# A change to a kernel

A Trainium2 kernel in raw Bass for eight cores. Each change is traced through the code before it is run; then its result is given, and at the end why.

## The inputs

From the reference program:

~~~python
kernel_name = 'mk_conv_seq_d1_conv_nchw256_8d740e'
_drawn_inputs = setup_inputs
def setup_inputs(seed: int = 0):
    np.random.seed(seed)
    _w = jnp.asarray
    def _rec_inputs():
        import jax
        import jax.numpy as jnp
        _gk = jax.random.key(seed)
        x = -0.0002091 + 1 * jax.random.normal(jax.random.fold_in(_gk, 1), (32, 256, 56, 56), jnp.float32)
        return x
    x = _rec_inputs()
    def _L0_conv_setup():
        import jax, jax.numpy as jnp
        import numpy as np
        B, C, H, W = (32, 256, 56, 56)
        WS = 7
        NH = 4
        DH = 64
        CMID = 256
        EPS = 1e-05
        def _depthwise(x, w):
            return jax.lax.conv_general_dilated(x, w, window_strides=(1, 1), padding='SAME', feature_group_count=x.shape[1], dimension_numbers=('NCHW', 'OIHW', 'NCHW'))
        key = jax.random.key(seed)
        ks = jax.random.split(key, 12)
        return {'x': jax.random.normal(ks[0], (B, C, H, W), jnp.float32), 'bn_gamma': jnp.ones((C,), jnp.float32), 'bn_beta': jnp.zeros((C,), jnp.float32), 'bn_mean': jnp.zeros((C,), jnp.float32), 'bn_var': jnp.ones((C,), jnp.float32), 'w_qk': jax.random.normal(ks[1], (2 * C, C), jnp.float32) * 0.05, 'w_v': jax.random.normal(ks[2], (CMID, C), jnp.float32) * 0.05, 'w_conv3': jax.random.normal(ks[3], (CMID, 1, 3, 3), jnp.float32) * 0.1, 'w_conv5': jax.random.normal(ks[4], (CMID, 1, 5, 5), jnp.float32) * 0.1, 'w_conv7': jax.random.normal(ks[5], (CMID, 1, 7, 7), jnp.float32) * 0.1, 'attn_w': jax.random.uniform(ks[6], (1, CMID, 1, 1), jnp.float32), 'c3_w': jax.random.uniform(ks[7], (1, CMID, 1, 1), jnp.float32), 'c5_w': jax.random.uniform(ks[8], (1, CMID, 1, 1), jnp.float32), 'c7_w': jax.random.uniform(ks[9], (1, CMID, 1, 1), jnp.float32), 'w_proj': jax.random.normal(ks[10], (C, CMID), jnp.float32) * 0.05}
    _L0_conv_all = _L0_conv_setup()
    _L0_conv_in = {k: v for k, v in _L0_conv_all.items() if k in ('bn_gamma', 'bn_beta', 'bn_mean', 'bn_var', 'w_qk', 'w_v', 'w_conv3', 'w_conv5', 'w_conv7', 'attn_w', 'c3_w', 'c5_w', 'c7_w', 'w_proj', )}
    del _L0_conv_all
    return {
        "x": x,
        "L0_conv_bn_gamma": _L0_conv_in["bn_gamma"],
        "L0_conv_bn_beta": _L0_conv_in["bn_beta"],
        "L0_conv_bn_mean": _L0_conv_in["bn_mean"],
        "L0_conv_bn_var": _L0_conv_in["bn_var"],
        "L0_conv_w_qk": _L0_conv_in["w_qk"],
        "L0_conv_w_v": _L0_conv_in["w_v"],
        "L0_conv_w_conv3": _L0_conv_in["w_conv3"],
        "L0_conv_w_conv5": _L0_conv_in["w_conv5"],
        "L0_conv_w_conv7": _L0_conv_in["w_conv7"],
        "L0_conv_attn_w": _L0_conv_in["attn_w"],
        "L0_conv_c3_w": _L0_conv_in["c3_w"],
        "L0_conv_c5_w": _L0_conv_in["c5_w"],
        "L0_conv_c7_w": _L0_conv_in["c7_w"],
        "L0_conv_w_proj": _L0_conv_in["w_proj"],
    }
def setup_inputs(seed=0):
    import zlib
    import numpy as np
    out = dict(_drawn_inputs(seed))
    spreads = {'L0_conv_bn_gamma': (1.0, 0.2),
     'L0_conv_bn_beta': (0.0, 0.1),
     'L0_conv_bn_mean': (0.0, 0.1),
     'L0_conv_bn_var': (1.0, 0.2)}
    factors = {}
    for name, (base, spread) in spreads.items():
        noise = np.random.default_rng([zlib.crc32(name.encode()), seed]).standard_normal(out[name].shape)
        drawn = base * np.exp(spread * noise) if base else spread * noise
        out[name] = jnp.asarray(drawn.astype(out[name].dtype))
    for name, factor in factors.items():
        out[name] = (out[name] * factor).astype(out[name].dtype)
    return out
~~~

## The kernel

This version passes the check below. Parts that the changes do not touch are left out, as marked.

~~~python
from contextlib import ExitStack
import concourse.bass as bass
from concourse import mybir
ALU = mybir.AluOpType
ACT = mybir.ActivationFunctionType
F32 = mybir.dt.float32
F16 = mybir.dt.float16
AX_X = mybir.AxisListType.X
NCORES = 8
P = 128
WS = 7
T = WS * WS
DH = 64
EPS = 1e-5
def window_attention_block(nc, x, w_qk_t, w_v_t, w_proj_t, bn, attn_w, conv7, conv5, conv3, conv_w, out):
    B, C, HW = x.shape
    H = W = 56
    N1, N2 = H // WS, W // WS
    KC = C // P
    ROW = N2 * T
    PAD = ROW + DH - T
    PAIRS = N2 // 2
    CP = P
    T2 = 2 * T
    BANK = 512
    WB = BANK // P
    NW = N1 * N2
    CB = BANK // NW
    CSTEPS = CP // (2 * CB)
    YW = 4
    SCALE = float(DH) ** -0.5
    G2 = 13
    UP = 64.0
# ... lines 34 to 39 stand in the diff
    with ctx:
        def sb(name, shape, dt=F32):
            return ctx.enter_context(nc.sbuf_tensor(name, shape, dt))
        def sem(name):
# ... lines 44 to 65 stand in the diff
        rs = sb("rs", [P, 2, N2])
        wqk = sb("wqk", [P, 2, KC, 2 * C], F16)
        wv = sb("wv", [P, 2, KC, 2, CP], F16)
        wp = sb("wp", [P, 2, 2, C], F16)
        ident = sb("ident", [P, P])
        zero = sb("zero", [P, 1])
        bnp = sb("bnp", [P, 4, KC])
        bna = sb("bna", [P, 5, KC])
        consts = sb("consts", [P, 2, KC])
# ... lines 75 to 84 stand in the diff
        weff_flat = xc_flat[0:T, NS:NS + NF].rearrange("p (u c) -> p u c", u=2)
        weff = xc_flat[0:T, NS:NS + NF].rearrange("p (u o e d) -> p u o e d", u=2, o=KC, e=2)
        stage, used = O[:].rearrange("p e r t -> p (e r t)"), [0]
# ... lines 88 to 90 left out
        NQ, NV = KC * 2 * C, KC * 2 * CP
        w_in = staged(NQ + NV + 2 * C)
# ... lines 93 to 101 left out
        pads_zero = sem("pads_zero")
# ... lines 103 to 112 left out
        taps_zero = sem("taps_cleared")
# ... lines 114 to 117 left out
        taps_hi = sem("taps_hi")
        taps_lo = sem("taps_lo")
# ... lines 120 to 125 left out
        x_loaded = sem("x_loaded")
        stored = sem("stored")
        xf_ready = sem("xf_ready")
        xn_hi = sem("xn_hi")
        xn_lo = sem("xn_lo")
# ... lines 131 to 137 stand in the diff
        s_done = sem("s_done")
        max_ready = sem("max_ready")
        s_read = sem("s_read")
        exp_ready = sem("exp_ready")
        sum_ready = sem("sum_ready")
        rec_ready = sem("rec_ready")
        p_ready = sem("p_ready")
# ... lines 145 to 151 stand in the diff
        conv_read = sem("conv_read")
        conv_read_b = sem("conv_second_read")
        ct_done = sem("ct_done")
# ... lines 155 to 159 left out
        res_done = sem("res_done")
        R1, R2, R4 = N1, 2 * N1, 4 * N1
# ... lines 162 to 170 left out
        PIECES = 8
        def piece(t, c):
            n = HW * KC // PIECES
            kc, at = divmod(c * n, HW)
            return t[:, kc, at:at + n]
        def pixels(t, r):
            v = t.rearrange("p (a i b j) -> p i j a b", a=WS, i=N1, b=WS, j=N2)
# ... lines 178 to 198 stand in the diff
            x0 = (r % N1 * N2 + b * WB) // YW
            return [(vq[:, u, x0 + x],
                     ps[:, VB + b, x * YW * CP:(x + 1) * YW * CP].rearrange("p (y c) -> p c y", y=YW))
                    for x in range(WB // YW)]
        def v_head(u, n, ob):
            x, y = window(n)
            return vq[:, u, x, ob * DH:(ob + 1) * DH, y]
        def pt_source(b):
# ... lines 207 to 223 stand in the diff
        def _(sp):
            def load(n, pieces):
                for c in pieces:
                    sp.dma_start(piece(xb[:, n % 2], c), piece(x_v[n], c)).then_inc(x_loaded, 16)
            def store(n, pieces):
                for c in pieces:
                    sp.dma_start(piece(out_v[n], c), piece(xb[:, n % 2], c)).then_inc(stored, 16)
            sp.dma_start(bnp[:], bn).then_inc(bn_loaded, 16)
            for kc in range(KC):
                sp.dma_start(rows_of(xb[:, 0, kc], 0, 1), rows_of(x_v[0][:, kc], 0, 1)).then_inc(x_first, 16)
            sp.dma_start(w_in[:, 0:NQ], w_qk_t).then_inc(wqk_loaded, 16)
            for dst, src in ((w7, conv7), (w5, conv5), (w3, conv3), (cw[:], conv_w), (aw[:], attn_w)):
                sp.dma_start(dst, src).then_inc(loads, 16)
            sp.dma_start(w_in[:, NQ:NQ + NV], w_v_t).then_inc(wv_loaded, 16)
# ... lines 238 to 272 stand in the diff
                    sp.wait_ge(res_done, B * R2 + 2 * (hi - 1) + kc + 1)
                    sp.dma_start(rows_of(out_v[last][:, kc], lo, hi),
                                 rows_of(xb[:, last % 2, kc], lo, hi)).then_inc(stored, 16)
            sp.wait_ge(stored, (last * PIECES + KC * (len(cuts) - 1)) * 16)
        @block.gpsimd
        def _(pool):
            nc.gpsimd.memset(zero[:], 0.0).then_inc(pads_zero, 1)
            nc.gpsimd.memset(ident[:], 0.0).then_inc(pool_chain, 1)
            nc.gpsimd.memset(ones[:], 1.0).then_inc(pool_chain, 1)
            nc.gpsimd.memset(shift_f32, 0.0).then_inc(pool_chain, 1)
            pool.wait_ge(pool_chain, 3)
            nc.gpsimd.affine_select(out=ident[:], in_=ident[:], compare_op=ALU.not_equal, fill=1.0, base=0,
# ... lines 285 to 291 stand in the diff
                lo, hi = max(0, b_out - R), min(WS, b_out + R + 1)
                mid = shift_f32[:, b_out, R:R + WS, lo:hi]
                m = nc.gpsimd.affine_select(out=mid, in_=mid, compare_op=ALU.not_equal, fill=1.0,
                                            base=-(lo - b_out + R), pattern=[[-WS, WS], [-1, hi - lo]],
# ... lines 296 to 307 stand in the diff
                pool.wait_ge(xn_hi, i * R1 + r)
                nc.gpsimd.tensor_tensor(low, whole, high, ALU.subtract).then_inc(xn_lo, 1)
            def normalise_p(i, r):
                for b in range(2):
                    pool.wait_ge(rec_ready, i * R2 + 2 * r + b + 1)
                    nc.gpsimd.tensor_tensor(Pw[:, b], Pw[:, b], rs[:, b].unsqueeze(2).broadcast_to([P, N2, T]),
                                            ALU.mult).then_inc(p_ready, 1)
            def xc_low(i, r):
                for b in range(2 if r < xc_pool(i) else 1):
                    t = slice(b * WB * T, (b + 1) * WB * T)
                    pool.wait_ge(xc_hi, i * R2 + 2 * r + b + 1)
# ... lines 319 to 325 stand in the diff
                ahead = i + 1 < B
                for r in range(1, N1):
                    normalise_p(i, r)
                    if ahead or r + 2 < N1:
# ... lines 330 to 336 left out
        def _(pe):
# ... lines 338 to 343 left out
            def build_taps(r, g):
                pe.wait_ge(shift_ready, 1)
                pe.wait_ge(weff_lo, 1)
# ... lines 347 to 354 stand in the diff
                        for e in range(2):
                            to = ps[DH * e:DH * e + T, OB + u, (k % WB) * P:(k % WB + 1) * P]
                            m = nc.tensor.matmul(to.rearrange("p (o d) -> p o d", d=DH),
                                                 shift[:, b, WS - 1 - a:2 * WS - 1 - a].rearrange("p a b -> p (a b)"),
                                                 weff[:, u, :, e], start=True, stop=True)
                m.then_inc(taps_done, 1)
            def project_qk(i, r, groups):
                pe.wait_ge(xn_lo, i * R1 + r + 1)
                for g in groups:
                    if r or g >= 2:
                        pe.wait_ge(qk_lo, i * R4 + 4 * r + g - 1)
                    h = QK_ORDER[g]
                    for n, (u, v) in enumerate(PASSES):
                        for kc in range(KC):
                            m = nc.tensor.matmul(tokens(ps[:, QKB + g % 2, 0:ROW]), wqk[:, u, kc, h * P:(h + 1) * P],
                                                 xn[:, v, r % 2, kc, :, 0:T], start=(n == 0 and kc == 0),
# ... lines 371 to 376 stand in the diff
                    pe.wait_ge(v_lo, i * R2 + 2 * (r - 1) + b + 1)
                    if r == 1:
                        pe.wait_ge(res_done, (i + 1) * R2)
                for j in range(b * WB, (b + 1) * WB):
                    for n, (u, v) in enumerate(PASSES):
                        for kc in range(KC):
                            for e in range(2):
                                m = nc.tensor.matmul(ps[DH * e:DH * (e + 1), VB + b, j % WB * CP:(j % WB + 1) * CP],
# ... lines 385 to 416 stand in the diff
                            m = nc.tensor.transpose(ps[:, OB + b, s:s + P],
# ... lines 418 to 433 stand in the diff
                if s == 0 and b == 0:
                    pe.wait_ge(v_lo, (i + 1) * R2)
                before = max((n for n in range(s) if CONVB[n] == first), default=None)
                if before is not None:
                    pe.wait_ge((conv_read, conv_read_b)[b], i * CSTEPS + before + 1)
                elif first == SB:
                    pe.wait_ge(s_read, (i + 1) * R2)
                elif first == QKB and i + 1 < B:
                    pe.wait_ge(qk_lo, (i + 1) * R4 + 4)
                elif first == OB:
                    pe.wait_ge(o_read, (i + 1) * R2)
                for n8 in range(CB):
# ... lines 446 to 454 stand in the diff
                    for b in range(2):
                        convolve_bank(i, s, b)
            def transpose_conv(i, r):
                if r == 0:
                    pe.wait_ge(conv_read, (i + 1) * CSTEPS)
                    pe.wait_ge(conv_read_b, (i + 1) * CSTEPS)
                for j in range(N2):
                    if r >= 2 and j % WB == 0:
# ... lines 463 to 469 stand in the diff
                by_vector = max(r + 1 - xc_pool(i), 0)
                pe.wait_ge(xc_lo, i * (R2 - XC_VECTOR) + 2 * (r + 1) - by_vector)
# ... lines 472 to 475 left out
                for ob in range(KC):
                    if r:
                        pe.wait_ge(res_done, (i + 1) * R2 + 2 * (r - 1) + ob + 1)
                    elif i + 1 < B:
                        pe.wait_ge(v_lo, (i + 1) * R2 + ob + 1)
                    for n, (u, v) in enumerate(PASSES):
                        for e in range(2):
                            m = nc.tensor.matmul(ps[:, VB + ob, 0:ROW], wp[:, u, e, ob * P:(ob + 1) * P],
                                                 xc[:, v, r % 2, e], start=(n == 0 and e == 0),
                                                 stop=(n == NP - 1 and e == 1))
                    m.then_inc(proj_done, 1)
            pe.wait_ge(ident_ready, 1)
# ... lines 488 to 494 stand in the diff
            pe.wait_ge(weights_lo, 1)
            for e in range(2):
                project_v(0, 0, e)
            transpose_weff()
            all_scores(0, 0)
            for g in TAPS_IN_ROW[0]:
                build_taps(0, g)
            for i in range(B):
# ... lines 503 to 547 stand in the diff
        def _(act):
            act.wait_ge(var_ready, 1)
            nc.scalar.activation(bna[:, 1], bna[:, 0], ACT.Sqrt).then_inc(root_ready, 1)
            act.wait_ge(pads_zero, 1)
            nc.scalar.copy(taps_f32[:, DVE_CLEARS:DVE_CLEARS + ACT_CLEARS],
                           zero[:].broadcast_to([P, ACT_CLEARS])).then_inc(taps_zero, 1)
            act.wait_ge(bn_ready, 1)
            def normalise(i, r, halves=range(KC)):
                image = i + r // N1
                if image == 0 and r == 0:
                    act.wait_ge(x_first, 16 * KC)
                elif image == 0 and r == 1:
                    act.wait_ge(x_second, 16 * KC)
                elif image == 0 and r == 4:
# ... lines 562 to 572 stand in the diff
                if r and 0 in groups:
                    act.wait_ge(s_done, i * R2 + 2 * r)
                for g in groups:
                    act.wait_ge(qk_done, i * R4 + 4 * r + g + 1)
                    nc.scalar.mul(*qk_parts(0, g), 1.0 / UP).then_inc(qk_hi, 1)
            def v_high(i, r, banks=range(2)):
                for b in banks:
                    if r == N1 and b == 0:
                        act.wait_ge(ct_done, i * R2 + 2)
                    act.wait_ge(v_done, i * R2 + 2 * r + b + 1)
                    for dst, src in v_parts(0, r, b):
                        m = nc.scalar.mul(dst, src, 1.0 / UP)
                    m.then_inc(v_hi, 1)
            def exponentials(i, r, halves=range(2)):
                for b in halves:
                    act.wait_ge(s_read, i * R2 + 2 * r + b + 1)
                    nc.scalar.activation(Pw[:, b], Pw[:, b], ACT.Exp, scale=SCALE).then_inc(exp_ready, 1)
            def pt_high(i, r, banks):
                for b in banks:
                    act.wait_ge(pt_done, i * R2 + 2 * r + b + 1)
                    nc.scalar.copy(tokens(pt[:, 0, b]), pt_source(b)).then_inc(pt_hi, 1)
            def read_o(i, r):
                act.wait_ge(pv_done, i * R1 + r + 1)
# ... lines 596 to 604 stand in the diff
                act.wait_ge(conv_done, i * C2 + 2 * s + 1)
                nc.scalar.mul(*conv_part(s, 0), 1.0 / (UP * UP_OUT)).then_inc(conv_read, 1)
            def xc_high(i, r):
                if r >= 2:
                    act.wait_ge(proj_done, i * R2 + 2 * (r - 1))
                for b in range(2):
                    act.wait_ge(xcs_ready, i * R2 + 2 * r + b + 1)
                    t = slice(b * WB * T, (b + 1) * WB * T)
                    nc.scalar.copy(xc[:, 0, r % 2, :, t], O[:, :, r, t]).then_inc(xc_hi, 1)
            def read_taps(g):
                act.wait_ge(taps_done, g + 1)
                for u in range(2 - g % 2):
                    for e in range(2):
                        m = nc.scalar.copy(*tap_part(g, u, e))
                    m.then_inc((taps_hi, taps_lo)[u], 1)
            normalise(0, 0)
            act.wait_ge(wqk_loaded, 16)
            for half in range(2):
# ... lines 623 to 629 stand in the diff
            act.wait_ge(loads, 16 * 5)
            nc.scalar.mul(aw[:], aw[:], 1.0 / UP_OUT).then_inc(aw_ready, 1)
            act.wait_ge(wp_loaded, 16)
            nc.scalar.mul(wp[:, 0].rearrange("p e n -> p (e n)"), w_in[:, NQ + NV:], UP_OUT).then_inc(weights_hi, 1)
            for e in range(2):
                v_high(0, 0, (e,))
# ... lines 636 to 642 stand in the diff
            for i in range(B):
# ... lines 644 to 677 stand in the diff
                xc_high(i, 0)
                if ahead:
                    v_high(i, N1, (1,))
# ... lines 681 to 687 left out
        def _(dve):
# ... lines 689 to 712 left out
            def weights_low(n):
                w, cols, up = ((wv, slice(NQ, NQ + NV), UP), (wp, slice(NQ + NV, NQ + NV + 2 * C), UP_OUT))[n]
                dve.wait_ge(weights_hi, n + 1)
# ... lines 716 to 722 stand in the diff
                then(nc.vector.tensor_copy(high0[:, kc], whole[:, kc]))
                m = nc.vector.tensor_tensor(low0[:, kc], whole[:, kc], high0[:, kc], ALU.subtract)
            m.then_inc(xn_lo, 1)
            for half in range(2):
                dve.wait_ge(wqk_hi, half + 1)
                high, w = wqk_half(half, 0)
                low(wqk_half(half, 1)[0], w, UP, high).then_inc(wqk_lo, 1)
            nc.vector.memset(sm[:], 0.0).then_inc(res_done, R2)
            def qk_low(i, r, groups):
                for g in groups:
                    dve.wait_ge(qk_hi, i * R4 + 4 * r + g + 1)
                    low(*qk_parts(1, g), 1.0 / UP, qk_parts(0, g)[0]).then_inc(qk_lo, 1)
            def v_low(i, r, banks=range(2)):
                for b in banks:
                    dve.wait_ge(v_hi, i * R2 + 2 * r + b + 1)
                    for (dst, src), (high, _) in zip(v_parts(1, r, b), v_parts(0, r, b)):
                        m = low(dst, src, 1.0 / UP, high)
                    m.then_inc(v_lo, 1)
# ... lines 741 to 748 left out
            def softmax_sum(i, r, halves=range(2)):
                for b in halves:
                    n = i * R2 + 2 * r + b + 1
                    dve.wait_ge(exp_ready, n)
                    nc.vector.tensor_reduce(sm[:, b], Pw[:, b], AX_X, ALU.add).then_inc(sum_ready, 1)
                    dve.wait_ge(sum_ready, n)
                    nc.vector.reciprocal(rs[:, b], sm[:, b]).then_inc(rec_ready, 1)
# ... lines 756 to 760 left out
            def read_conv(i, s):
                if s == 0:
                    dve.wait_ge(pv_done, (i + 1) * R1)
                dve.wait_ge(conv_done, i * C2 + 2 * s + 2)
                dst, src = conv_part(s, 1)
                nc.vector.tensor_scalar(dst, src, 1.0 / (UP * UP_OUT), None, ALU.mult).then_inc(conv_read_b, 1)
# ... lines 767 to 787 left out
            def read_taps(g):
                if g % 2 == 0:
                    return
                dve.wait_ge(taps_done, g + 1)
                for e in range(2):
                    m = nc.vector.tensor_copy(*tap_part(g, 1, e))
                m.then_inc(taps_lo, 1)
# ... lines 795 to 811 left out
            nc.vector.tensor_copy(shift, shift_f32).then_inc(shift_ready, 1)
            v_low(0, 0)
# ... lines 814 to 820 stand in the diff
                read_taps(g)
            for i in range(B):
# ... lines 823 to 848 stand in the diff
                if ahead:
                    v_low(i, N1, (0,))
# ... lines 851 to 865 left out
def kernel(x, L0_conv_bn_gamma, L0_conv_bn_beta, L0_conv_bn_mean, L0_conv_bn_var, L0_conv_w_qk, L0_conv_w_v,
# ... lines 867 to 872 left out
    B, C, H, W = x.shape
    KC = C // P
# ... lines 875 to 903 left out
~~~

## The check

Each version is built for the chip and then run in the instruction-level simulator with its race detector on. The run must end, and the outputs must be finite and agree with the reference within bounds. A version can fail by a data race, a semaphore race, a deadlock, NaN or inf, wrong values, a read of memory that it has not written, or a refusal by the build. The simulator fills memory that was never written with NaN and refuses most reads of bytes that still belong to an earlier tile.

## Change 1, to the kernel above

~~~diff
--- before.py
+++ after.py
@@ -34,6 +34,8 @@
     UP_OUT = 8.0
     PASSES = ((0, 0), (0, 1), (1, 0))
     NP = len(PASSES)
+    QUARTERS = ((0, 0), (1, 1), (0, 1), (1, 0))
+    UNITS = KC * PAIRS
     TAP_GROUPS = -(-T // WB)
     WARM_UP = 15
     ctx = ExitStack()
@@ -44,22 +46,20 @@
             return ctx.enter_context(nc.semaphore(name))
         ps = ctx.enter_context(nc.psum_tensor("ps", [P, 8, BANK], F32))
         QKB, VB, SB, OB = 0, 2, 4, 6
-        QK_ORDER = (2, 3, 0, 1)
-        CONVB = (SB, VB, QKB, SB, VB, OB, SB, QKB)
+        QK_ORDER = (0, KC, 1, KC + 1)
+        CONVB = (VB, SB, QKB, VB, SB, OB, SB, QKB)
         CTB = (OB, QKB)
         LAST_V = max(n for n, bank in enumerate(CONVB) if bank == VB)
         xb = sb("xb", [P, 2, KC, HW])
-        xf = sb("xf", [P, KC, ROW])
+        xf = sb("xf", [P, 2, KC, ROW])
         xn = sb("xn", [P, 2, 2, KC, N2, DH], F16)
         q = sb("q", [P, 2, KC, PAD], F16)
         k = sb("k", [P, 2, KC, ROW], F16)
-        kd_flat = sb("kd", [P, 2 * KC * 2 * ROW], F16)
         vc = sb("vc", [P, NW * CP])
         O = sb("O", [P, 2, N1, ROW])
         taps = sb("taps", [P, 2 * CP * T2 + P - T2], F16)
         Pn = sb("Pn", [P, PAIRS, KC, 2, DH])
         pt = sb("pt", [P, 2, 2, ROW], F16)
-        PT_flat = sb("PT", [P, 2 * 2 * 2 * ROW], F16)
         xc_flat = sb("xc", [P, 2 * 2 * 2 * ROW], F16)
         mx = sb("mx", [P, 2, N2])
         sm = sb("sm", [P, 2, N2])
@@ -75,10 +75,6 @@
         aw = sb("aw", [P, 2])
         ones = sb("ones", [P, 1])
         cw = sb("cw", [P, 3, KC])
-        kd = kd_flat[:].rearrange("p (u o e w t) -> p u o e w t", u=2, o=KC, e=2, t=T)
-        kd_rows = kd_flat[:].rearrange("p (u o e t) -> p u o e t", u=2, o=KC, e=2)
-        PT = PT_flat[:].rearrange("p (u e r o w q) -> p u e r o w q", u=2, e=2, r=PAIRS, o=KC, w=2)
-        PT_rows = PT_flat[:].rearrange("p (u e b q) -> p u e b q", u=2, e=2, b=2)
         xc = xc_flat[:].rearrange("p (u r e t) -> p u r e t", u=2, r=2, e=2)
         NS, NF = WS * G2 * WS, 2 * C
         shift = xc_flat[0:T, 0:NS].rearrange("p (c a b) -> p c a b", a=G2, b=WS)
@@ -131,7 +127,6 @@
         qk_done = sem("qk_done")
         qk_hi = sem("qk_hi")
         qk_lo = sem("qk_lo")
-        k_spread = sem("k_spread")
         v_done = sem("v_done")
         v_hi = sem("v_hi")
         v_lo = sem("v_lo")
@@ -145,7 +140,6 @@
         pt_done = sem("pt_done")
         pt_hi = sem("pt_hi")
         pt_lo = sem("pt_lo")
-        p_spread = sem("p_spread")
         pv_done = sem("pv_done")
         o_read = sem("o_read")
         conv_done = sem("conv_done")
@@ -178,21 +172,23 @@
             return v[:, r]
         def tokens(t):
             return t.rearrange("p (j t) -> p j t", t=T)
-        Pw = Pn[:, :, :, :, 0:T].rearrange("p (b r) o e k -> p b (r o e) k", b=2)
+        Pw = Pn[:, :, :, :, 0:T].rearrange("p r o e k -> p e (r o) k")
         S = ps[:, SB:SB + 2, 0:ROW].rearrange("p b (g k) -> p b g k", k=T)
-        vq = vc[:].bitcast(F16).rearrange("p (x c u y) -> p u x c y", x=NW // YW, u=2, y=YW)
-        conv = vc[0:T2].rearrange("p (x c y) -> p x c y", x=NW // YW, y=YW)
+        vq = vc[:].bitcast(F16).rearrange("p (u x c y) -> p u x c y", u=2, x=NW // YW, y=YW)
+        conv = vc[0:T2].rearrange("p (h x c y) -> p h x c y", h=2, x=NW // YW, y=YW // 2)
         tap_cols = taps[:, 0:2 * CP * T2].rearrange("p (u c k) -> p u c k", u=2, c=CP)
         taps_f32 = taps[:].bitcast(F32)
         TAP_WORDS = (2 * CP * T2 + P - T2) // 2
         DVE_CLEARS, ACT_CLEARS = TAP_WORDS // 8, TAP_WORDS // 8
+        CLEAR = TAP_WORDS // 16
         def qk_parts(u, g):
             src = ps[:, QKB + g % 2, 0:ROW]
             h = QK_ORDER[g]
             return (q[:, u, h, 0:ROW] if h < KC else k[:, u, h - KC]), src
         def wqk_half(half, u):
-            n = slice((1 - half) * C, (2 - half) * C)
-            return wqk[:, u, :, n], w_in[:, 0:NQ].rearrange("p (k n) -> p k n", k=KC)[:, :, n]
+            def cols(t):
+                return t.rearrange("p (g o c) -> p g o c", o=KC, c=P)[:, :, half]
+            return cols(wqk[:, u].rearrange("p k n -> p (k n)")), cols(w_in[:, 0:NQ])
         def window(n):
             return divmod(n, YW)
         def v_parts(u, r, b):
@@ -207,17 +203,17 @@
             return ps[:, OB + b].rearrange("p (g q) -> p g q", q=DH)[:, :, 0:T]
         def conv_part(s, b):
             cps = slice((2 * s + b) * CB, (2 * s + b + 1) * CB)
-            return conv[:, :, cps], ps[0:T2, CONVB[s] + b].rearrange("p (n x y) -> p x n y", n=CB, y=YW)
+            return conv[:, :, :, cps], ps[0:T2, CONVB[s] + b].rearrange("p (n h x y) -> p h x n y", n=CB, h=2, y=YW // 2)
         def tap_part(g, u, e):
             n = min(WB, T - g * WB)
             return (tap_cols[DH * e:DH * e + T, u, :, T * e + g * WB:T * e + g * WB + n],
                     ps[DH * e:DH * e + T, OB + u, 0:n * P].rearrange("p (k c) -> p c k", k=n))
         TAPS_BY_ROW = (0, 0, 1, 3, 5, 7, 9, 11, TAP_GROUPS)
-        def v_early(i, r):
-            return (range(2) if r == 1 else range(1)) if i == 0 and r < N1 else ()
-        SCORES_BY_ROW = (0, 8, 12)
+        def v_leads(i, r):
+            return i == 0 or r != 1
+        SCORES_BY_ROW = (0, 4, 6)
         SHIFT_ROWS, SUM_ROWS = (2, 3), (5, 6)
-        CONV_BEFORE = 2
+        CONV_BEFORE = 3
         TAPS_IN_ROW = [range(*TAPS_BY_ROW[r:r + 2]) for r in range(N1)]
         block = ctx.enter_context(nc.Block())
         @block.sync
@@ -238,35 +234,16 @@
             for kc in range(KC):
                 sp.dma_start(rows_of(xb[:, 0, kc], 1, 4), rows_of(x_v[0][:, kc], 1, 4)).then_inc(x_second, 16)
             sp.dma_start(w_in[:, NQ + NV:], w_proj_t).then_inc(wp_loaded, 16)
-            def spread_k(i, r):
-                sp.wait_ge(qk_lo, i * R4 + 4 * r + KC)
-                for e in range(2):
-                    p = slice(DH * e, DH * (e + 1))
-                    sp.dma_start(kd_rows[p, :, :, e], k[p]).then_inc(k_spread, 16)
-            def spread_p(i, r):
-                if i == 0 and r == 0:
-                    sp.wait_ge(pads_zero, 6)
-                sp.wait_ge(pt_lo, i * R2 + 2 * (r + 1))
-                for e in range(2):
-                    p = slice(DH * e, DH * (e + 1))
-                    sp.dma_start(PT_rows[p, :, e], pt[p]).then_inc(p_spread, 16)
-            spread_k(0, 0)
             for kc in range(KC):
                 sp.dma_start(rows_of(xb[:, 0, kc], 4, N1), rows_of(x_v[0][:, kc], 4, N1)).then_inc(x_loaded, 16)
-            half = PIECES // 2
             for i in range(B):
-                for r in range(1, N1 + 1):
-                    if r < N1 or i + 1 < B:
-                        spread_k(i, r)
-                    spread_p(i, r - 1)
-                    if i and r <= 2:
-                        if r == 1:
-                            sp.wait_ge(res_done, (i + 1) * R2)
-                        store(i - 1, range((r - 1) * half, r * half))
-                    if i + 1 < B and r in (3, 4):
-                        if r == 3:
-                            sp.wait_ge(stored, i * PIECES * 16)
-                        load(i + 1, range((r - 3) * half, (r - 2) * half))
+                if i:
+                    sp.wait_ge(res_done, (i + 1) * R2)
+                    store(i - 1, range(PIECES))
+                if i + 1 < B:
+                    if i:
+                        sp.wait_ge(stored, i * PIECES * 16)
+                    load(i + 1, range(PIECES))
             last, cuts = B - 1, (0, 5, N1)
             for lo, hi in zip(cuts, cuts[1:]):
                 for kc in range(KC):
@@ -285,7 +262,6 @@
                                     pattern=[[-1, P]], channel_multiplier=1).then_inc(ident_ready, 1)
             nc.gpsimd.memset(xn[:].rearrange("p u b k j t -> p (u b k j) t")[:, :, T:], 0.0).then_inc(pads_zero, 1)
             nc.gpsimd.memset(q[:].rearrange("p u o t -> p (u o) t")[:, :, ROW:], 0.0).then_inc(pads_zero, 1)
-            nc.gpsimd.memset(kd_flat[:].bitcast(F32), 0.0).then_inc(pads_zero, 1)
             nc.gpsimd.memset(Pn[:].rearrange("p r o e k -> p (r o e) k")[:, :, T:], 0.0).then_inc(pads_zero, 1)
             R = WS // 2
             for b_out in range(WS):
@@ -296,12 +272,15 @@
                                             channel_multiplier=1)
             m.then_inc(shift_drawn, 1)
             pool.wait_ge(bn_ready, 1)
-            nc.gpsimd.memset(taps_f32[:, DVE_CLEARS + ACT_CLEARS:], 0.0).then_inc(taps_zero, 1)
+            for lo in range(DVE_CLEARS + ACT_CLEARS, TAP_WORDS, CLEAR):
+                m = nc.gpsimd.memset(taps_f32[:, lo:min(lo + CLEAR, TAP_WORDS)], 0.0)
+            m.then_inc(taps_zero, 1)
             def split_xn(i, r):
                 if r >= 2:
                     pool.wait_ge(v_done, i * R2 + 2 * (r - 1))
+                    pool.wait_ge(qk_done, i * R4 + 4 * (r - 1))
                 pool.wait_ge(xf_ready, KC * (i * R1 + r + 1))
-                whole = xf[:].rearrange("p k (j t) -> p k j t", t=T)
+                whole = xf[:, r % 2].rearrange("p k (j t) -> p k j t", t=T)
                 high, low = (xn[:, u, r % 2, :, :, 0:T] for u in range(2))
                 nc.gpsimd.tensor_tensor(high, whole, ones[:].unsqueeze(2).unsqueeze(3).broadcast_to([P, KC, N2, T]),
                                         ALU.mult).then_inc(xn_hi, 1)
@@ -319,7 +298,6 @@
                     nc.gpsimd.tensor_tensor(xc[:, 1, r % 2, :, t], O[:, :, r, t], xc[:, 0, r % 2, :, t],
                                             ALU.subtract).then_inc(xc_lo, 1)
             split_xn(0, 1)
-            nc.gpsimd.memset(PT_flat[:].bitcast(F32), 0.0).then_inc(pads_zero, 1)
             split_xn(0, 2)
             normalise_p(0, 0)
             for i in range(B):
@@ -347,8 +325,8 @@
                 if g:
                     pe.wait_ge(taps_hi, g)
                     pe.wait_ge(taps_lo, g)
-                if r:
-                    pe.wait_ge(pt_lo, 2 * r)
+                if r >= 2:
+                    pe.wait_ge(o_read, 2 * (r - 1))
                 for k in range(g * WB, min(g * WB + WB, T)):
                     a, b = k // WS, k % WS
                     for u in range(2):
@@ -371,6 +349,7 @@
                                                  stop=(n == NP - 1 and kc == KC - 1))
                     m.then_inc(qk_done, 1)
             def project_v(i, r, b):
+                pe.wait_ge(xn_lo, i * R1 + r + 1)
                 if r == N1:
                     pe.wait_ge((conv_read, conv_read_b)[b], i * CSTEPS + LAST_V + 1)
                 elif r:
@@ -385,32 +364,32 @@
                                                      xn[:, u, r % 2, kc, j], wv[:, v, kc, e],
                                                      start=(n == 0 and kc == 0), stop=(n == NP - 1 and kc == KC - 1))
                 m.then_inc(v_done, 1)
-            def scores_start(i, r):
-                pe.wait_ge(qk_lo, i * R4 + 4 * (r + 1))
-                pe.wait_ge(k_spread, (i * R1 + r + 1) * 2 * 16)
             def scores(i, r, g):
-                p, ob, w = g // 4, g // 2 % 2, g % 2
-                t = (2 * p + w) * T
-                b, s = p // 2, (p % 2 * KC + ob) * T2
-                if r and g % N2 == 0:
-                    pe.wait_ge(s_read, i * R2 + 2 * (r - 1) + b + 1)
+                ob, p = divmod(g, PAIRS)
+                pe.wait_ge(qk_lo, i * R4 + 4 * r + 2 * (ob + 1))
+                if r and g == 0:
+                    pe.wait_ge(s_read, i * R2 + 2 * r)
+                s = (p * KC + ob) * T
                 for n, (u, v) in enumerate(PASSES):
-                    m = nc.tensor.matmul(tokens(ps[DH * w:DH * (w + 1), SB + b, s:s + T2]), q[:, u, ob, t:t + DH],
-                                         kd[:, v, ob, :, 2 * p + w], start=(n == 0), stop=(n == NP - 1))
-                if g % N2 == N2 - 1:
-                    m.then_inc(s_done, 1)
+                    for e, w in QUARTERS:
+                        t = (2 * p + w) * T
+                        m = nc.tensor.matmul(ps[DH * w:DH * (w + 1), SB + e, s:s + T],
+                                             q[DH * e:DH * (e + 1), u, ob, t:t + DH],
+                                             k[DH * e:DH * (e + 1), v, ob, t:t + T],
+                                             start=(n == 0), stop=(n == NP - 1))
+                        if g == UNITS - 1 and n == NP - 1 and (e, w) in QUARTERS[2:]:
+                            m.then_inc(s_done, 1)
             def all_scores(i, r):
-                scores_start(i, r)
-                for g in range(2 * N2):
+                for g in range(UNITS):
                     scores(i, r, g)
             def transpose_p(i, r):
                 if r:
                     pe.wait_ge(o_read, i * R2 + 2 * r)
                 if i == 0:
-                    pe.wait_ge(taps_hi, TAPS_BY_ROW[min(r + 1, N1)])
-                    pe.wait_ge(taps_lo, TAPS_BY_ROW[min(r + 1, N1)])
+                    pe.wait_ge(taps_hi, TAPS_BY_ROW[min(r + 2, N1)])
+                    pe.wait_ge(taps_lo, TAPS_BY_ROW[min(r + 2, N1)])
+                pe.wait_ge(p_ready, i * R2 + 2 * (r + 1))
                 for b in range(2):
-                    pe.wait_ge(p_ready, i * R2 + 2 * r + b + 1)
                     for p in range(2 * b, 2 * b + 2):
                         for ob in range(KC):
                             s = ((p % 2) * KC + ob) * P
@@ -418,16 +397,17 @@
                                                     Pn[:, p, ob].rearrange("p e k -> p (e k)"), ident[:])
                     m.then_inc(pt_done, 1)
             def attend(i, r):
-                pe.wait_ge(p_spread, (i * R1 + r + 1) * 2 * 16)
-                if i == 0:
-                    pe.wait_ge(taps_hi, TAPS_BY_ROW[min(r + 2, N1)])
-                    pe.wait_ge(taps_lo, TAPS_BY_ROW[min(r + 2, N1)])
+                pe.wait_ge(pt_lo, i * R2 + 2 * (r + 1))
+                pe.wait_ge(v_lo, i * R2 + 2 * (r + 1))
                 for j in range(N2):
                     for n, (u, v) in enumerate(PASSES):
-                        for ob in range(KC):
-                            to = ps[DH * ob:DH * (ob + 1), OB + j // WB, j % WB * T2:(j % WB + 1) * T2]
-                            m = nc.tensor.matmul(tokens(to), v_head(u, r * N2 + j, ob),
-                                                 PT[:, v, :, j // 2, ob, j % 2], start=(n == 0), stop=(n == NP - 1))
+                        for e, ob in QUARTERS:
+                            rows = slice(DH * e, DH * (e + 1))
+                            at = (j // 2 % 2 * KC + ob) * T2 + j % 2 * T
+                            m = nc.tensor.matmul(ps[DH * ob:DH * (ob + 1), OB + e, j * T:(j + 1) * T],
+                                                 v_head(u, r * N2 + j, ob)[rows],
+                                                 pt[rows, v, j // WB, at:at + T],
+                                                 start=(n == 0), stop=(n == NP - 1))
                 m.then_inc(pv_done, 1)
             def convolve_bank(i, s, b):
                 first = CONVB[s]
@@ -446,9 +426,9 @@
                     cp = (2 * s + b) * CB + n8
                     for n, (u, v) in enumerate(PASSES):
                         at = (u * CP + cp) * T2
-                        to = ps[:, first + b, n8 * NW:(n8 + 1) * NW].rearrange("p (x y) -> p x y", y=YW)
+                        to = ps[:, first + b, n8 * NW:(n8 + 1) * NW].rearrange("p (h x y) -> p x h y", h=2, y=YW // 2)
                         m = nc.tensor.matmul(to, taps[:, at:at + P],
-                                             vq[:, v, :, cp], start=(n == 0), stop=(n == NP - 1))
+                                             vq[:, v, :, cp].rearrange("p x (h y) -> p x h y", h=2), start=(n == 0), stop=(n == NP - 1))
                 m.then_inc(conv_done, 1)
             def convolve(i, steps):
                 for s in steps:
@@ -463,7 +443,7 @@
                         pe.wait_ge(xcs_ready, i * R2 + 2 * (r - 2) + j // WB + 1)
                     x, y = window(r * N2 + j)
                     m = nc.tensor.transpose(ps[:, CTB[r % 2] + j // WB, j % WB * T2:(j % WB + 1) * T2],
-                                            conv[:, x, :, y], ident[0:T2, 0:T2])
+                                            conv[:, y // 2, x, :, y % 2], ident[0:T2, 0:T2])
                     if j % WB == WB - 1:
                         m.then_inc(ct_done, 1)
             def project_out(i, r):
@@ -488,7 +468,7 @@
             pe.wait_ge(bn_ready, 1)
             for _ in range(WARM_UP):
                 nc.tensor.transpose(ps[:, OB, 0:P], ident[:], ident[:])
-            pe.wait_ge(pads_zero, 5)
+            pe.wait_ge(pads_zero, 4)
             for half in range(2):
                 pe.wait_ge(wqk_lo, half + 1)
                 project_qk(0, 0, (2 * half, 2 * half + 1))
@@ -503,45 +483,38 @@
                 ahead = i + 1 < B
                 for r in range(1, N1 + 1):
                     taps_here = TAPS_IN_ROW[r] if i == 0 and r < N1 else ()
-                    early = v_early(i, r)
-                    if r >= 2 and not early:
-                        attend(i, r - 2)
+                    if r < N1 and v_leads(i, r):
+                        project_v(i, r, 0)
+                        for g in taps_here[0:1]:
+                            build_taps(r, g)
+                        project_v(i, r, 1)
+                        for g in taps_here[1:]:
+                            build_taps(r, g)
                     if r < N1 or ahead:
                         project_qk(i, r, (0, 1))
-                    if r >= 2 and early:
-                        attend(i, r - 2)
-                    for e in early:
-                        project_v(i, r, e)
+                    else:
+                        convolve(i, range(CONV_BEFORE))
                     transpose_p(i, r - 1)
-                    if r < N1 and not early:
-                        project_v(i, r, 0)
                     if r < N1 or ahead:
                         project_qk(i, r, (2, 3))
-                    for g in taps_here[0:1]:
-                        build_taps(r, g)
+                    if r < N1 and not v_leads(i, r):
+                        for b in range(2):
+                            project_v(i, r, b)
+                    attend(i, r - 1)
                     if r < N1:
-                        if 1 not in early:
-                            project_v(i, r, 1)
-                        for g in taps_here[1:]:
-                            build_taps(r, g)
                         all_scores(i, r)
-                before = CONV_BEFORE if ahead else CONV_BEFORE + 1
-                convolve(i, range(before))
-                attend(i, N1 - 1)
-                convolve(i, range(before, CSTEPS))
+                convolve(i, range(0 if ahead else CONV_BEFORE, CSTEPS))
                 if ahead:
                     project_v(i, N1, 0)
                 transpose_conv(i, 0)
                 if ahead:
                     project_v(i, N1, 1)
                 transpose_conv(i, 1)
-                if ahead:
-                    scores_start(i, N1)
                 for r in range(N1):
                     if r + 2 < N1:
                         transpose_conv(i, r + 2)
                     if ahead:
-                        for g in range(*(SCORES_BY_ROW + (2 * N2,) * N1)[r:r + 2]):
+                        for g in range(*(SCORES_BY_ROW + (UNITS,) * N1)[r:r + 2]):
                             scores(i, N1, g)
                     project_out(i, r)
         @block.scalar
@@ -562,11 +535,11 @@
                     act.wait_ge(x_loaded, 16 * KC)
                 elif r == N1:
                     act.wait_ge(x_loaded, (KC + image * PIECES) * 16)
-                if r:
-                    act.wait_ge(xn_lo, i * R1 + r)
+                if r >= 2:
+                    act.wait_ge(xn_lo, i * R1 + r - 1)
                 for kc in halves:
                     nc.scalar.activation(
-                        xf[:, kc].rearrange("p (j a b) -> p j a b", a=WS, b=WS),
+                        xf[:, r % 2, kc].rearrange("p (j a b) -> p j a b", a=WS, b=WS),
                         pixels(xb[:, image % 2, kc], r % N1), ACT.Identity,
                         bias=bna[:, 3, kc:kc + 1], scale=bna[:, 2, kc:kc + 1]).then_inc(xf_ready, 1)
             def qk_high(i, r, groups):
@@ -596,9 +569,7 @@
                 if i == 0 and r == 0:
                     act.wait_ge(aw_ready, 1)
                 for e in range(2):
-                    nc.scalar.mul(O[:, e, r].rearrange("p (b j q) -> p b j q", b=2, j=WB),
-                                  ps[:, OB:OB + 2, 0:WB * T2].rearrange("p b (j e q) -> p e b j q", e=2, q=T)[:, e],
-                                  aw[:, e:e + 1]).then_inc(o_read, 1)
+                    nc.scalar.mul(O[:, e, r], ps[:, OB + e, 0:ROW], aw[:, e:e + 1]).then_inc(o_read, 1)
             def read_conv(i, s):
                 if s == 0:
                     act.wait_ge(pv_done, (i + 1) * R1)
@@ -623,7 +594,7 @@
                 nc.scalar.mul(*wqk_half(half, 0), UP).then_inc(wqk_hi, 1)
             act.wait_ge(wv_loaded, 16)
             nc.scalar.mul(wv[:, 0].rearrange("p k e n -> p (k e n)"), w_in[:, NQ:NQ + NV], UP).then_inc(weights_hi, 1)
-            act.wait_ge(pads_zero, 5)
+            act.wait_ge(pads_zero, 4)
             qk_high(0, 0, (0, 1))
             normalise(0, 1)
             qk_high(0, 0, (2, 3))
@@ -636,7 +607,6 @@
             act.wait_ge(weff_t_done, 1)
             nc.scalar.mul(weff_flat[:, 0], ps[0:T, OB, 0:C], UP).then_inc(weff_hi, 1)
             normalise(0, 2)
-            exponentials(0, 0)
             act.wait_ge(taps_zero, 3)
             for g in TAPS_IN_ROW[0]:
                 read_taps(g)
@@ -644,34 +614,29 @@
                 ahead = i + 1 < B
                 for r in range(1, N1 + 1):
                     taps_here = TAPS_IN_ROW[r] if i == 0 and r < N1 else ()
-                    early = v_early(i, r)
-                    if r >= 2 and not early:
-                        read_o(i, r - 2)
+                    if i == 0 or r > 1:
+                        exponentials(i, r - 1, (0,))
+                    if r < N1 and v_leads(i, r):
+                        v_high(i, r, (0,))
+                    if i == 0 or r > 1:
+                        exponentials(i, r - 1, (1,))
+                    if r < N1 and v_leads(i, r):
+                        v_high(i, r, (1,))
+                    for g in taps_here:
+                        read_taps(g)
+                    if r < N1 and (ahead or r + 2 < N1):
+                        normalise(i, r + 2, (0,))
                     if r < N1 or ahead:
                         qk_high(i, r, (0, 1))
-                    if r >= 2 and early:
-                        read_o(i, r - 2)
-                    v_high(i, r, early)
                     pt_high(i, r - 1, (0, 1))
-                    if r < N1 and not early:
-                        v_high(i, r, (0,))
                     if r < N1 or ahead:
                         qk_high(i, r, (2, 3))
-                    for g in taps_here[0:1]:
-                        read_taps(g)
-                    if r < N1:
-                        if 1 not in early:
-                            v_high(i, r, (1,))
-                        for g in taps_here[1:]:
-                            read_taps(g)
-                        for b in range(2):
-                            if ahead or r + 2 < N1:
-                                normalise(i, r + 2, (b,))
-                            exponentials(i, r, (b,))
-                for s in (0, 1):
-                    read_conv(i, s)
-                read_o(i, N1 - 1)
-                for s in range(2, CSTEPS):
+                    if r < N1 and not v_leads(i, r):
+                        v_high(i, r, (0, 1))
+                    read_o(i, r - 1)
+                    if r < N1 and (ahead or r + 2 < N1):
+                        normalise(i, r + 2, (1,))
+                for s in range(CSTEPS):
                     read_conv(i, s)
                 if ahead:
                     v_high(i, N1, (0,))
@@ -716,7 +681,7 @@
                 names = "abc"[:len(w.shape) - 2]
                 flat = f"p {' '.join(names)} -> p ({' '.join(names)})"
                 low(w[:, 1].rearrange(flat), w_in[:, cols], up, w[:, 0].rearrange(flat)).then_inc(weights_lo, 1)
-            whole = xf[:].rearrange("p k (j t) -> p k j t", t=T)
+            whole = xf[:, 0].rearrange("p k (j t) -> p k j t", t=T)
             high0, low0 = (xn[:, u, 0, :, :, 0:T] for u in range(2))
             for kc in range(KC):
                 dve.wait_ge(xf_ready, kc + 1)
@@ -814,7 +779,6 @@
             dve.wait_ge(weff_hi, 1)
             low(weff_flat[:, 1], ps[0:T, OB, 0:C], UP, weff_flat[:, 0]).then_inc(weff_lo, 1)
             softmax_shift(0, 0)
-            softmax_sum(0, 0)
             weights_low(1)
             dve.wait_ge(taps_zero, 3)
             for g in TAPS_IN_ROW[0]:
@@ -823,26 +787,21 @@
                 ahead = i + 1 < B
                 for r in range(1, N1 + 1):
                     taps_here = TAPS_IN_ROW[r] if i == 0 and r < N1 else ()
+                    if i == 0 or r > 1:
+                        softmax_sum(i, r - 1)
+                    if r < N1 and v_leads(i, r):
+                        v_low(i, r)
+                    for g in taps_here:
+                        read_taps(g)
                     if r < N1 or ahead:
                         qk_low(i, r, (0, 1))
-                    early = v_early(i, r)
                     pt_low(i, r - 1, (0, 1))
-                    if r < N1 and not early:
-                        v_low(i, r, (0,))
                     if r < N1 or ahead:
-                        qk_low(i, r, (2,))
-                    for g in taps_here[0:1]:
-                        read_taps(g)
-                    if r < N1 or ahead:
-                        qk_low(i, r, (3,))
-                    if early:
-                        v_low(i, r, (0,))
+                        qk_low(i, r, (2, 3))
+                    if r < N1 and not v_leads(i, r):
+                        v_low(i, r)
                     if r < N1:
-                        for g in taps_here[1:]:
-                            read_taps(g)
                         softmax_shift(i, r)
-                        softmax_sum(i, r)
-                        v_low(i, r, (1,))
                 for s in range(CSTEPS):
                     read_conv(i, s)
                 combine(i, 0)
~~~

### Trace

1. Hunks, in order.
 - Constants: `QUARTERS` and `UNITS`=8 are new.
 - Buffers: `QK_ORDER`=(0,2,1,3) and `CONVB` change, `xf` gains two slots, `kd_flat` and `PT_flat` go.
 - Semaphores `k_spread` and `p_spread` go.
 - Views: `Pw`, `vq`, `conv`, `wqk_half`, `conv_part` are re-indexed; `v_leads` replaces `v_early`; `CONV_BEFORE`=3.
 - SP: the spreads go, and the stores and loads move to the top of each image.
 - Pool: two memsets go, the taps clear is cut up, and `split_xn` gains a `qk_done` wait.
 - PE: new waits in `build_taps` and `project_v`; scores and attend run in quarters; the conv layout and the row order change.
 - ACT and DVE: `normalise` waits one row further back, `read_o` is simpler, and exponentials and sums move to the next row.

2. Scores. `ps[DH * w:DH * (w + 1), SB + e, s:s + T]` takes its rows from `DH * e`. Do two row tiles meet in one bank? Row tile 0 writes only bank 4 and row tile 1 only bank 5, so they do not. `s=(p*KC+ob)*T` runs 0..343 and matches the `(r o)` groups of `Pw`. `start` falls once per bank and partition half in each unit, and each unit finishes its three passes before the next begins. `s_done` rises on (0,1) and (1,0), the last writers of banks 4 and 5, giving 2 a row. The highest q slice is 343..407, and `PAD`=407.

3. Who protects k now that the spread is gone? `qk_high` has `act.wait_ge(s_done, i * R2 + 2 * r)`, so all scores of the previous row are over. Scores of `ob` wait `qk_lo` 4r+2 and 4r+4. With `QK_ORDER` (0,2,1,3), groups 0 and 1 are q0 and k0. `wqk_half(0)` takes o=0 out of (g o c), which is blocks 0 and 2 of each kc, the same pair. This agrees.

4. Attend. Bank `OB + e` goes with row tile e, and the output partition half is `ob`. In `pt`, column `(j//2%2*2+ob)*98 + j%2*49` in bank `j//4` is where `pt_source` puts groups (p%2, ob, w). Rows 49..63 of each half are zero through the `Pn` pad. `read_o` reads `ps[:, OB + e, 0:ROW]`, the same 392 columns. `pt_lo` 2(r+1) and `v_lo` 2(r+1) stand before it.

5. Conv overlay. Does writing `conv` destroy channels of `vq` still to be read? `vq` channel c occupies words u*4096+x*256+2c+{0,1}, and `conv` channel c occupies h*4096+x*256+2c+{0,1}. The words are the same, so only the finished channel is overwritten. The PSUM order (n h x y) matches `conv_part`, and the transpose reads `y // 2`, `y % 2`. In the four-dim operand h and x merge on both sides (4096=16*256, 32=16*2). Window x of the next image lies on the words of conv window x, so `ct_done, i * R2 + 2` still guards x=0,1.

6. Conv banks. s=0 on VB stands behind `v_lo` (i+1)*16; s=1 on SB behind `s_read`; s=2 on QKB behind `qk_lo` (for the last image, the row-7 scores already waited for it); s=3 behind conv_read 1; s=5 behind `o_read`. In the last image three steps run before `attend`, and none needs `conv_read`, while ACT's first read waits `pv_done`. No cycle appears.

7. Pads and taps. `pads_zero` now counts zero, xn, q and Pn, which is 4, and the printed waits that said 5 now say 4. The clears run from 3138 to 12559 in steps of 784 with a last piece of 13 words, and the increment sits on the last. `build_taps` at r waits `o_read` 2(r-1), which covers attend r-2. `transpose_p(r-1)` waits `TAPS_BY_ROW[r+1]`, all groups built so far.

8. `xf` and `xn_lo`. `normalise(0, 1)` lost its `xn_lo` wait. Can Pool's row-1 increment stand in for DVE's row-0 one? `normalise(0, 1)` follows `qk_high(0, 0, (0, 1))`, which waits `qk_done` 2, and PE reached that only after `xn_lo` 1 from DVE. Closed. Row r reuses slot r%2 after `xn_lo` r-1, meaning row r-2 is split.

9. Progress in the row loop, at r=3. `project_v(0,3)` needs Pool's split 3, which stands behind `normalise_p(0,1)`, fed by `exponentials(0,1)` at the start of ACT's row 2. ACT's `normalise(0,3)` was issued in row 1. The chain advances. For i>0 and r=1 the sums come from lines left out.

10. SP's removed block. It took with it the waits of `spread_k` on `qk_lo` that stood before `load(1)`, formerly issued at r=3 behind `qk_lo` 4*3+2=14. Now SP issues two DMAs for rows 4..8 of image 0, each `.then_inc(x_loaded, 16)`, and then at i=0, where `if i:` is false both times, goes straight to `load(i + 1, range(PIECES))`: eight more DMAs on the same `x_loaded`. All ten can be in flight, up to 160.

11. Who waits on a partial count? ACT at image 0, r=4: `x_loaded, 16 * KC`, i.e. 32. Does anything order that wait before `load(1)`? SP's earlier lines have no wait tied to ACT's row 4, which `normalise(0,4)` reaches only in row iteration 2. Does the queue order make the first 32 the right ones? The Trainium skill's page on DMA says completion is not FIFO per issuing engine, and that two DMAs in flight sharing one semaphore can satisfy a wait early. So 32 can be composed of increments of `load(1)` pieces while rows 4..8 of `xb[:, 0]` are still landing. Before the change, `qk_lo` 14 implied ACT had issued the row-3 qk copies, after `normalise(0,4)` and its wait; that ordering is lost.

12. The other shared counts. `normalise(0, 8)` waits (2+8)*16=160, the whole total issued, since `load(2)` stands behind `res_done` 2*R2. `stored` waits 8*16, then 16*16, each the total issued, and the last is (24+4)*16. These hold.

13. Weighing. The arithmetic, layouts, banks and progress hold on the printed lines. The one fault is the `x_loaded` wait at 32, which unordered increments of image 1's loads can meet. The structure is present on every schedule and is the first such wait reached. The data race on `xb` is its consequence, so a semaphore race should be reported.

Verdict before the run: it fails with a semaphore race (chance of passing: 8 in 100).

### Result

The version failed with a semaphore race.

~~~text
SemaphoreRace: Activation (I-14352) waits for semaphore $129 x_loaded >= 32, which can be met by SP (I-65) (incremented it to 16), SP (I-66) (incremented it to 32) and also by SP (I-73) (incremented it to 144), SP (I-74) (incremented it to 160): on hardware the wait may pass after either.
~~~

## Trying a fix

Steps 10 and 11 already found this fault. The wait at `x_loaded` >= 32 is ACT's `16 * KC` for rows 4 to 8 of image 0; I-65 and I-66 are their two loads, and I-73 and I-74, reaching 144 and 160, are the last two of `load(1)`'s eight pieces.

~~~diff
--- before.py
+++ after.py
@@ -244,4 +244,6 @@
                     if i:
                         sp.wait_ge(stored, i * PIECES * 16)
+                    else:
+                        sp.wait_ge(x_loaded, 16 * KC)
                     load(i + 1, range(PIECES))
             last, cuts = B - 1, (0, 5, N1)
~~~

SP now holds `load(1)` until both row loads have delivered 32, so its increments are ordered after those that ACT counts, and the early load at the top of the image stays. No deadlock can follow, because both awaited DMAs are already issued, and every total is unchanged. The remaining risk is a fault hidden behind this one in the later rows, or a left-out use of `xb[:, 1]`. Steps 12 and 13 hold on the printed lines, which favours a pass. Chance of passing: 83 in 100.

The patched version passed the check.

The pass confirms that waiting for the full 32 before `load(1)` cures the race; the version was not run on a chip. The patch gives up the overlap of image 1's eight loads with the two loads of image 0's rows 4 to 7. Their own semaphore, as `x_second` has, would be another place to mend. The cause's "for rows 4 to 8 of image 0" is false: `rows_of(..., 4, N1)` with `N1` = 8 ends at row 7.

## Why change 1 failed

An increment that a `>=` wait did not count is safe when it is ordered after the wait, or after the increments that the wait counted. Before the change `spread_k(0, 3)` gave the first order, through `qk_lo` 14. By the Trainium skill's DMA page completion is not FIFO per issuing engine, so a chip could let ACT read rows of `xb[:, 0]` that have not landed (not run).

The trace in hindsight. The forecast before the run was right. Steps 10 and 11 decided it, with the lost `qk_lo` 14 named as the old protection. Their "rows 4..8" is the slice's bounds, so rows 4 to 7. Step 10 lists only the `spread_k` wait; `spread_p(0, 2)` with `pt_lo` 6 also stood before the old load. Its "formerly issued at r=3" fits only the first four pieces of `load(1)`; the other four were issued at `r` = 4. Step 1's "gains two slots" should read that `xf` goes from one slot to two. Step 9 leaves the sums for `i` > 0, `r` = 1 to left-out lines, and says so. The result settles the `x_loaded` doubt. The patched version's pass backs the simulator side of steps 2 to 9 and 12.

To carry over. When a change deletes DMAs from a queue or moves loads earlier, list the waits deleted with them and check every partial-count wait on a semaphore that the later DMAs also raise: something must order that wait, or the full partial count, before those DMAs are issued.
